# A change to a kernel

A Trainium2 kernel in raw Bass. Each change is traced through the code before it is run; then its result is given, and at the end why.

## The inputs

The reference program's inputs, by name, type and shape:

~~~text
x: float32 [8, 100, 1024]
ctx_2048: float32 [8, 722, 1024]
L0_attn_Wq: float32 [1024, 1024]
L0_attn_Wk: float32 [1024, 1024]
L0_attn_Wv: float32 [1024, 2048]
L0_attn_Wg: float32 [1024, 2048]
L0_attn_Wo: float32 [2048, 1024]
L0_attn_g_norm_weight: float32 [256]
L0_xattn_wq: float32 [1024, 2048]
L0_xattn_wk: float32 [1024, 512]
L0_xattn_wv: float32 [1024, 512]
L0_xattn_wo: float32 [2048, 1024]
L0_xattn_wk_ctx: float32 [1024, 512]
L0_xattn_wv_ctx: float32 [1024, 512]
L0_xattn_q_norm_w: float32 [128]
L0_xattn_k_norm_w: float32 [128]
L0_ffn_w_gate: float32 [4096, 1024]
L0_ffn_w_up: float32 [4096, 1024]
L0_ffn_w_down: float32 [1024, 4096]
~~~

## The kernel

This version passes the check below. Parts that the changes do not touch are left out, as marked.

~~~python
from contextlib import ExitStack
import numpy as np
import concourse.bass as bass
from concourse import mybir
F32 = mybir.dt.float32
F32R = mybir.dt.float32r
ALU = mybir.AluOpType
ACT = mybir.ActivationFunctionType
AX = mybir.AxisListType
ds = bass.ds
P = 128
B, T, D = 8, 100, 1024
NT = B * T
HALF = NT // 2
KT = D // P
RH, RDV = 8, 256
QH_N, KV_N, HD = 16, 4, 128
GRP = QH_N // KV_N
PARTS = ((0, 512), (512, NT))
CTX = 722
KEYS = CTX + T
# ... lines 22 to 26 left out
KEYS_E = -(-KEYS // 4) * 4
# ... lines 28 to 34 left out
U_CTX, U_RET = 0, 8
# ... lines 36 to 54 left out
def split_hi(c, act, u, loop=0, per4=0):
    act.wait_ge(c.raw[(u // 2) % 2], 16 * per4 * loop + 16 * (u // 4 + 1))
    if u >= U_RET + 2:
        act.wait_ge(c.unit_done, 4 * per4 * loop + (u - U_RET - 1))
    act.activation(c.WH[:, u % 2, :], raw_unit(c, u), ACT.Copy).then_inc(c.w_hi, 1)
def split_lo(c, dve, u, loop=0, per4=0):
    dve.wait_ge(c.w_hi, 4 * per4 * loop + (u + 1))
# ... lines 62 to 72 left out
def unit_matmuls(c, pe, slot, bank, xh, xl, before=None, k_first=False):
    halves_first = [(h, k) for h in range(2) for k in range(KT)]
    for h, k in sorted(halves_first, key=lambda hk: hk[1]) if k_first else halves_first:
        cols = slice(*PARTS[h])
# ... lines 77 to 83 left out
        mm = pe.matmul(out, wl, xh[:, k, cols], start=False, stop=(k == KT - 1))
    mm.then_inc(c.unit_done, 1)
def turn_values(c, pe, src, bank, offset, stride):
    for b in range(B):
        at = offset + b * stride
        mm = pe.transpose(c.PS[0:T, bank + at // 512, at % 512:at % 512 + P],
                          src[:, b * T:(b + 1) * T], c.ID[:])
    return mm
# ... lines 92 to 95 left out
def phase_context(c, nc, sem):
    with ExitStack() as ctx:
        sb = lambda name, shape, dt=F32: ctx.enter_context(nc.sbuf_tensor(name, shape, dt))
        KWH, KWL = sb("KWH", [P, KV_N, UNIT], F32R), sb("KWL", [P, KV_N, UNIT], F32R)
        CH, CL = [None, None], [None, None]
# ... lines 101 to 106 left out
        SQ = sb("CSQ", [P, 2, CA])
        SQH, SQL = sb("CSQH", [P, 2, CA], F32R), sb("CSQL", [P, 2, CA], F32R)
        ONE = sb("CONE", [P, P], F32R)
# ... lines 110 to 120 left out
        def gpsimd(pool):
# ... lines 122 to 133 left out
            pool.memset(c.ONES_DV[:], 1.0 / RDV).then_inc(c.made, 1)
            pool.memset(c.EPS5[:], 1e-5).then_inc(c.made, 1)
        def sync(sp):
# ... lines 137 to 177 left out
            sp.wait_ge(chunk_lo, 2 * B + 1)
# ... lines 179 to 234 left out
        def vector(dve):
# ... lines 236 to 296 left out
            for g in range(2):
                dve.wait_ge(first_hi, g + 1)
                k = slice(4 * g, 4 * g + 4)
# ... lines 300 to 308 left out
            with dve.Fori(1, B - 1) as b:
                body(b, False)
            body(B - 1, True)
        def tensor(pe):
            def keys(b, e, h):
# ... lines 314 to 317 left out
                for k in range(KT):
# ... lines 319 to 321 left out
                    mm = pe.matmul(out, wl, CH[e][:, k, 0:w], start=False, stop=(k == KT - 1))
                mm.then_inc(k_raw, 1)
# ... lines 324 to 330 left out
            def values(b, e, t):
# ... lines 332 to 336 left out
                for k in range(KT):
# ... lines 338 to 341 left out
                    mm = pe.matmul(out, ch, vwl[:, k, :], start=False, stop=(k == KT - 1))
                mm.then_inc(v_raw, 1)
            with pe.Fori(0, B) as b:
# ... lines 345 to 403 left out
        return sum(1 if each else KT for each in self.folded[:h])
# ... lines 405 to 456 left out
def half_unit(c, pe, wh, wl, bank, xh, xl, h, before=None):
    cols = slice(h * HALF, (h + 1) * HALF)
    out = c.PS[:, bank, 0:HALF]
    for k in range(KT):
        if before is not None:
            before(k)
        w = slice(k * P, (k + 1) * P)
        pe.matmul(out, wh[:, w], xh[:, k, cols], start=(k == 0), stop=False)
        pe.matmul(out, wh[:, w], xl[:, k, cols], start=False, stop=False)
        mm = pe.matmul(out, wl[:, w], xh[:, k, cols], start=False, stop=(k == KT - 1))
    return mm
def paired_half_units(c, pe, weights, banks, xh, xl, h, before):
    cols = slice(h * HALF, (h + 1) * HALF)
    for k in range(KT):
        before(k)
        w = slice(k * P, (k + 1) * P)
        last = []
        for (wh, wl), bank in zip(weights, banks):
            out = c.PS[:, bank, 0:HALF]
            pe.matmul(out, wh[:, w], xh[:, k, cols], start=(k == 0), stop=False)
            pe.matmul(out, wh[:, w], xl[:, k, cols], start=False, stop=False)
            last.append(pe.matmul(out, wl[:, w], xh[:, k, cols], start=False, stop=(k == KT - 1)))
    return last
def phase_retention(c, nc, sem, before, norm):
    with ExitStack() as ctx:
# ... lines 482 to 487 left out
        SH, SL = sb("SH", [T, NT], F32R), sb("SL", [T, NT], F32R)
        SQ = sb("SQ", [P, 2, NT])
        RS = sb("RS", [P, NT])
        sb("GAP", [P, 184])
        O = [sb("O0", [P, 2, 2, NT], F32R), sb("QK", [P, 2, 2, NT], F32R)]
        VHL = sb("VHL", [P, 2, B * RDV], F32R)
        OR = sb("OR", [P, 2, NT])
        T1 = sb("T1", [P, NT])
        QK = [[O[1][:, n, part, :] for part in range(2)] for n in range(2)]
        VH, VL = (VHL[0:T, part, :].rearrange("p (b n) -> p b n", n=RDV) for part in range(2))
        names = ("turned", "roped", "qk_hi", "qk_lo", "v_hi", "v_lo",
                 "s_raw", "s_masked", "s_hi", "s_lo", "gated", "o_raw", "o_sq", "o_sq_sum", "o_var", "o_ln",
                 "o_rs", "o_gated", "o_normed", "o_hi", "o_lo", "wo_raw", "r_added",
                 "v_kept", "v_turned", "wo_last")
        (turned, roped, qk_hi, qk_lo, v_hi, v_lo, s_raw, s_masked, s_hi, s_lo,
         gated, o_raw, o_sq, o_sq_sum, o_var, o_ln, o_rs, o_gated, o_normed, o_hi, o_lo, wo_raw,
         r_added, v_kept, v_turned, wo_last) = (sem("r_" + n) for n in names)
        R, XH, XL = c.R, c.XH, c.XL
        WV, WO, WG = 2, 4, 6
        WO_BANKS = [(0, 2)[n % 2] for n in range(KT)]
        VT = SQ
        END = RH - 1
        U_OUT = U_V - 4
        OUT_BANKS, HALF_BANKS = (0, 1, 4, 5, 6, 7, 2, 3), (0, 1, 4, 5)
        def end_weights(n, part):
            return VHL[:, part, n * UNIT:(n + 1) * UNIT]
        def unit_no(unit, i, first):
            if first or i is END:
                return U_RET + (0 if first else 54) + (unit - 2 if unit >= WG else unit), 0
            return U_RET + 6 + unit, i - 1
# ... lines 518 to 520 left out
        def sync(sp):
            sp.wait_ge(before.v_raw, 6 * B)
            sp.dma_start(DECAY[:], c.decay).then_inc(c.const_in, 16)
            sp.dma_start(GNW[:], c.gnw).then_inc(c.const_in, 16)
            weight_stream(c, sp, U_RET // 2 + 2, 2 * RH)
        def scalar(act):
            def weights_ahead(unit, i, first):
                u, loop = unit_no(unit, i, first)
                split_hi(c, act, u + 2, loop, 2)
# ... lines 530 to 533 left out
            def end_hi(n):
# ... lines 535 to 538 left out
                else:
                    act.wait_ge(c.unit_done, U_OUT - U_RET + n - 3)
                    act.activation(c.WH[:, n - 2, :], raw_unit(c, u), ACT.Copy).then_inc(c.w_hi, 1)
            def head(i, first):
                end = i is END
                for n in range(2):
                    weights_ahead(n, i, first)
                    act.wait_ge(roped, 2 * i + (n + 1))
                    act.activation(QK[n][0][:], T1[:], ACT.Copy).then_inc(qk_hi, 1)
                for t in range(2):
                    weights_ahead(WV + t, i, first)
                    act.activation(halves(VT[:, t, :]), row800(c, 4 + 2 * t),
                                   ACT.Copy).then_inc(v_kept, 1)
                if not first and not end:
                    weights_ahead(WO, i, first)
                act.wait_ge(v_turned, i + 1)
                act.activation(VH[:].rearrange("p (g b) n -> p g (b n)", b=2),
                               c.PS[0:T, 4:8, :], ACT.Copy).then_inc(v_hi, 1)
                if not first and not end:
                    weights_ahead(WO + 1, i, first)
                act.wait_ge(s_masked, i + 1)
                act.activation(SH[:], SM[:], ACT.Copy).then_inc(s_hi, 1)
                if not end:
                    weights_ahead(WG, i, first)
                else:
                    act.wait_ge(c.unit_done, U_OUT - 1 - U_RET)
                act.activation(halves(G[:, 0, :]), row800(c, 2), ACT.Silu).then_inc(gated, 1)
                act.wait_ge(o_raw, i + 1)
                act.activation(SQ[:].rearrange("p t (h n) -> p (t h) n", h=2),
                               c.PS[:, 4:8, 0:HALF], ACT.Square).then_inc(o_sq, 1)
                if not end:
                    weights_ahead(WG + 1, i, first)
                else:
                    for n in range(3):
                        end_hi(n)
                    act.wait_ge(c.unit_done, U_OUT - U_RET)
                act.activation(halves(G[:, 1, :]), row800(c, 0), ACT.Silu).then_inc(gated, 1)
                if end:
                    end_hi(3)
                act.preload_act_table_set("natural_log_exp_and_others")
                act.wait_ge(o_var, i + 1)
                rsqrt_from(c, act, halves(RS[:]), banks2(c, 2), c.EPS5[:], o_ln,
                           i + 1).then_inc(o_rs, 1)
                for t in range(2):
                    act.wait_ge(o_normed, 2 * i + (t + 1))
                    act.activation(O[end][:, 0, t, :], OR[:, t, :], ACT.Copy).then_inc(o_hi, 1)
            act.wait_ge(c.made, 6)
            head(0, True)
            with act.Fori(1, END) as i:
                head(i, False)
            head(END, False)
# ... lines 590 to 595 left out
        def vector(dve):
            dve.wait_ge(c.made, 6)
            dve.wait_ge(c.const_in, 112)
            cos = c.COS[:].unsqueeze(1).broadcast_to([P, B, T])
            def rope(n, i, first, between):
                dve.wait_ge(c.unit_done, n + 1 if first else 8 * i + (n - 1))
                dve.tensor_tensor(batches(T1[:]), batches800(c, 2 * n), cos, ALU.mult)
                for lo in (0, 64):
                    hi = 64 - lo
                    ins = dve.tensor_tensor(
                        batches(T2[lo:lo + 64]), batches800(c, 2 * n, hi, hi + 64),
                        c.SIN[lo:lo + 64].unsqueeze(1).broadcast_to([64, B, T]), ALU.mult)
                ins.then_inc(turned, 1)
                dve.wait_ge(turned, 2 * i + (n + 1))
                dve.tensor_tensor(T1[:], T1[:], T2[:], ALU.add).then_inc(roped, 1)
                between()
                dve.wait_ge(qk_hi, 2 * i + (n + 1))
                dve.tensor_tensor(QK[n][1][:], T1[:], QK[n][0][:].bitcast(F32),
                                  ALU.subtract).then_inc(qk_lo, 1)
                dve.wait_ge(qk_lo, 2 * i + (n + 1))
            def weights_ahead(unit, i, first):
                u, loop = unit_no(unit, i, first)
                split_lo(c, dve, u + 2, loop, 2)
            def add_output(n, i):
                if n % 4 == 3:
                    dve.wait_ge(c.unit_done, 8 * i + (n // 4 + 3))
                else:
                    dve.wait_ge(wo_raw, 6 * i + (n + 1 - n // 4 - 6))
                dve.tensor_tensor(halves(R[:, n, :]), halves(R[:, n, :]),
                                  row800(c, WO_BANKS[n]), ALU.add).then_inc(r_added, 1)
# ... lines 626 to 631 left out
                                  ALU.subtract).then_inc(c.w_lo, 1)
            def values_lo(v):
                u = U_V + v
                dve.wait_ge(c.w_hi, u + 1)
                dve.tensor_tensor(c.VW[:, v, 1, :], raw_unit(c, u), c.VW[:, v, 0, :].bitcast(F32),
                                  ALU.subtract).then_inc(c.w_lo, 1)
            def add_last(h, n):
                dve.wait_ge(wo_last, KT * h + n + 1)
                r = norm.tile(R, n, h)
                bank = HALF_BANKS[n % 4] if h else OUT_BANKS[n]
                dve.tensor_tensor(r, r, c.PS[:, bank, 0:HALF], ALU.add).then_inc(r_added, 1)
                norm.add_row(dve, h, n, r_added, 8 * END - 8 + KT * h + n + 1)
            def head(i, first):
                end = i is END
                rope(0, i, first, lambda: weights_ahead(0, i, first))
                rope(1, i, first, lambda: weights_ahead(1, i, first))
                for t in range(2):
                    weights_ahead(WV + t, i, first)
                if not first and not end:
                    for n in range(4):
                        add_output(n, i)
                    weights_ahead(WO, i, first)
                dve.wait_ge(v_hi, i + 1)
                dve.tensor_tensor(VL[:].rearrange("p (g b) n -> p g (b n)", b=2),
                                  c.PS[0:T, 4:8, :],
                                  VH[:].bitcast(F32).rearrange("p (g b) n -> p g (b n)", b=2),
                                  ALU.subtract).then_inc(v_lo, 1)
                if not first and not end:
                    for n in range(4, KT):
                        add_output(n, i)
                    weights_ahead(WO + 1, i, first)
                dve.wait_ge(s_raw, i + 1)
                for h in range(2):
                    decay = DECAY[:, ds(i, 1), :].broadcast_to([T, 4, T])
                    ins = dve.tensor_tensor(
                        batches(SM[:, h * HALF:(h + 1) * HALF]),
                        c.PS[0:T, h, 0:HALF].rearrange("p (b t) -> p b t", t=T), decay,
                        ALU.mult)
                ins.then_inc(s_masked, 1)
                dve.wait_ge(s_hi, i + 1)
                dve.tensor_tensor(SL[:], SM[:], SH[:].bitcast(F32),
                                  ALU.subtract).then_inc(s_lo, 1)
                if not end:
                    weights_ahead(WG, i, first)
                dve.wait_ge(o_sq, i + 1)
                dve.tensor_tensor(SQ[:, 0, :], SQ[:, 0, :], SQ[:, 1, :],
                                  ALU.add).then_inc(o_sq_sum, 1)
                if not end:
                    weights_ahead(WG + 1, i, first)
                else:
# ... lines 682 to 688 left out
                if end:
# ... lines 690 to 696 left out
                for t in range(2):
                    dve.wait_ge(o_hi, 2 * i + (t + 1))
                    dve.tensor_tensor(O[end][:, 1, t, :], OR[:, t, :],
                                      O[end][:, 0, t, :].bitcast(F32),
                                      ALU.subtract).then_inc(o_lo, 1)
            head(0, True)
            with dve.Fori(1, END) as i:
                head(i, False)
            head(END, False)
# ... lines 706 to 725 left out
        def tensor(pe):
            def weights(unit, i, first):
                if first or i is END:
                    pe.wait_ge(c.w_lo, unit_no(unit, i, first)[0] + 1)
                else:
                    pe.wait_ge(c.w_lo, 8 * i + (U_RET - 2 + unit + 1))
            def output_tile(bank, part, wh, wl, oh, ol, n, start, stop):
                cols = slice(*part)
                out = c.PS[:, bank, 0:part[1] - part[0]]
                for t in range(2):
                    w = slice(((n % 4) * 2 + t) * P, ((n % 4) * 2 + t + 1) * P)
                    pe.matmul(out, wh[:, w], oh[:, t, cols], start=(start and t == 0), stop=False)
                    pe.matmul(out, wh[:, w], ol[:, t, cols], start=False, stop=False)
                    mm = pe.matmul(out, wl[:, w], oh[:, t, cols], start=False,
                                   stop=(stop and t == 1))
                return mm
            def project_output(i, tiles):
                for n in tiles:
                    if n % 4 == 0:
                        pe.wait_ge(c.w_lo, 8 * i + (U_RET + (n // 4 + 3)))
# ... lines 746 to 751 left out
                    for h in range(2):
                        mm = output_tile(WO_BANKS[n] + h, PARTS[h], c.WH[:, n // 4, :], c.WL[:, n // 4, :],
                                         O[0][:, 0], O[0][:, 1], n, True, True)
                    mm.then_inc(c.unit_done if n % 4 == 3 else wo_raw, 1)
            def project_last():
                def weights_of(n, head):
                    if n < 4:
                        return end_weights(head, 0), end_weights(head, 1)
                    return c.WH[:, head, :], c.WL[:, head, :]
                def tile(bank, h, n, head, start, stop):
                    return output_tile(bank, (h * HALF, (h + 1) * HALF), *weights_of(n, head), O[head][:, 0],
                                       O[head][:, 1], n, start, stop)
# ... lines 764 to 777 left out
                        pe.wait_ge(o_lo, 2 * RH)
                    tile(OUT_BANKS[n], 0, n, 1, False, True).then_inc(wo_last, 1)
                for n in range(KT):
                    if n == 1:
                        norm.take_mean(pe, 0)
                    if n == 4:
                        norm.take_variance(pe, 0)
                    pe.wait_ge(r_added, 8 * END - 8 + (n + 1 if n < 4 else KT + n - 3))
                    mm = tile(HALF_BANKS[n % 4], 1, n, 0, True, False)
                    if n == KT - 1:
                        mm.then_inc(c.unit_done, 4)
                    tile(HALF_BANKS[n % 4], 1, n, 1, False, True).then_inc(wo_last, 1)
            def head(i, first):
                end = i is END
                weights(0, i, first)
                if first:
                    pe.wait_ge(c.made, 6)
                    pe.wait_ge(before.k_out, 4 + 8 * B - 2)
                else:
                    pe.wait_ge(gated, 2 * i)
                unit_matmuls(c, pe, 0, 0, XH, XL,
                             (lambda h, k: pe.wait_ge(c.x_lo, k + 1)) if first else None,
                             k_first=first)
                weights(1, i, first)
                if first:
                    pe.wait_ge(before.k_out, 4 + 8 * B)
                else:
                    pe.wait_ge(o_ln, i)
                unit_matmuls(c, pe, 1, 2, XH, XL)
                if first:
                    pe.wait_ge(before.v_out, 2 + 6 * B)
                    pe.wait_ge(before.k_ln, 2 + 8 * B)
                else:
                    pe.wait_ge(o_gated, i)
                for t in range(2):
                    weights(WV + t, i, first)
                    unit_matmuls(c, pe, t, 4 + 2 * t, XH, XL)
                if not first and not end:
                    project_output(i, range(4))
                pe.wait_ge(v_kept, 2 * i + 2)
                for t in range(2):
                    mm = turn_values(c, pe, VT[:, t, :], 4, t * P, RDV)
                mm.then_inc(v_turned, 1)
                if not first and not end:
                    project_output(i, range(4, KT))
                pe.wait_ge(qk_lo, 2 * i + 2)
                if not first and not end:
                    pe.wait_ge(r_added, 8 * i - 1)
                for b in range(B):
                    out = c.PS[0:T, b // 4, (b % 4) * T:(b % 4 + 1) * T]
                    cols = slice(b * T, (b + 1) * T)
                    (qh, ql), (kh, kl) = QK
                    pe.matmul(out, kh[:, cols], qh[:, cols], start=True, stop=False)
                    pe.matmul(out, kh[:, cols], ql[:, cols], start=False, stop=False)
                    mm = pe.matmul(out, kl[:, cols], qh[:, cols], start=False, stop=True)
                mm.then_inc(s_raw, 1)
                if not first and not end:
                    pe.wait_ge(r_added, 8 * i)
                weights(WG, i, first)
                unit_matmuls(c, pe, 0, 2, XH, XL)
                pe.wait_ge(v_lo, i + 1)
                pe.wait_ge(s_lo, i + 1)
                def weigh(n):
                    t, b = n // B, n % B
                    out = c.PS[:, 4 + 2 * t + b // 4, (b % 4) * T:(b % 4 + 1) * T]
                    cols = slice(b * T, (b + 1) * T)
                    vh, vl = VH[:, b, t * P:(t + 1) * P], VL[:, b, t * P:(t + 1) * P]
                    pe.matmul(out, vh, SH[:, cols], start=True, stop=False)
                    pe.matmul(out, vh, SL[:, cols], start=False, stop=False)
                    mm = pe.matmul(out, vl, SH[:, cols], start=False, stop=True)
                    if n == 2 * B - 1:
                        mm.then_inc(o_raw, 1)
# ... lines 850 to 853 left out
                weights(WG + 1, i, first)
# ... lines 855 to 857 left out
                for h in range(2):
                    mm = pe.matmul(c.PS[:, 2 + h, 0:HALF], c.ONES_DV[:],
                                   SQ[:, 0, h * HALF:(h + 1) * HALF], start=True, stop=True)
                mm.then_inc(o_var, 1)
            head(0, True)
            with pe.Fori(1, END) as i:
                head(i, False)
            head(END, False)
            project_last()
        return sync, scalar, vector, tensor, r_added
def phase_heads(c, nc, sem, before, norm, r_added):
    HEADS = QH_N + KV_N
    TURNS = HEADS // 4
    with ExitStack() as ctx:
        sb = lambda n, shape, dt=F32: ctx.enter_context(nc.sbuf_tensor("h_" + n, shape, dt))
        T1, T2 = sb("T1", [P, 2, NT]), sb("T2", [P, NT])
        SQ, RS = sb("SQ", [P, NT]), sb("RS", [P, 2, NT])
        SQH, SQL = sb("SQH", [P, NT], F32R), sb("SQL", [P, NT], F32R)
        ONE = sb("ONE", [P, P], F32R)
        squared, sq_hi, sq_lo, taken, var, ln, rs, roped, out = (sem("h_" + n) for n in (
            "squared", "sq_hi", "sq_lo", "taken", "var", "ln", "rs", "roped", "out"))
        v_kept, v_turned, v_copied = sem("h_v_kept"), sem("h_v_turned"), sem("h_v_copied")
        stored = c.kv_stored
        VF = c.QX[:, 12 * NT:14 * NT].rearrange("p (s n) -> p s n", s=2)
        VT = c.QX[0:T, 20 * NT - KV_N * B * HD:20 * NT].rearrange("p (v b d) -> p v b d", v=KV_N, b=B)
# ... lines 883 to 888 left out
        def sync(sp):
            weight_stream(c, sp, U_V // 2 + 2, 2)
            for v in range(KV_N):
                sp.wait_ge(v_copied, v + 1)
                for lo, hi, chunk, row in ((0, P - SELF_P, SELF_C, SELF_P),
                                           (P - SELF_P, T, SELF_C + 1, 0)):
                    sp.dma_start(
                        c.vscr[:, v, row:row + hi - lo, chunk, :].rearrange("b p d -> p b d"),
                        VT[lo:hi, v, :, :]).then_inc(stored, 16)
            weight_stream(c, sp, U_V // 2 + 6, 1)
            for v in range(KV_N):
                sp.wait_ge(out, 2 + v + 1)
                sp.dma_start(c.kscr[:, v, :, CTX:KEYS].rearrange("b p t -> p b t"),
# ... lines 902 to 905 left out
            sp.wait_ge(before.k_stored[0], 16 * B + 16)
            sp.wait_ge(before.k_stored[1], 16 * B + 16)
            sp.wait_ge(before.v_stored, 16 * 6 * B)
            sp.dma_start(c.KRAW[:, 0:KEYS], c.kscr[0, 0]).then_inc(c.k_in, 16)
        def tensor(pe):
            def variance(j, i):
                pe.wait_ge(sq_lo, 4 * i + (j + 2))
                pe.wait_ge(ln, 4 * i + (j + 1))
                for h in range(2):
                    bank = c.PS[:, 4 + 2 * (j % 2) + h, 0:HALF]
                    cols = slice(h * HALF, (h + 1) * HALF)
                    pe.matmul(bank, ONE[:], SQH[:, cols], start=True, stop=False)
                    mm = pe.matmul(bank, ONE[:], SQL[:, cols], start=False, stop=True)
                mm.then_inc(var, 1)
            def turned(v):
                pe.wait_ge(v_kept, v + 1)
                turn_values(c, pe, VF[:, v % 2, :], 2 * v, 0, HD).then_inc(v_turned, 1)
            for h in range(2):
# ... lines 924 to 933 left out
                if h == 1:
                    for mm in pair:
                        mm.then_inc(c.unit_done, 1)
                for v in range(2, KV_N):
# ... lines 938 to 943 left out
                    mm = half_unit(c, pe, c.VW[:, v, 0, :], c.VW[:, v, 1, :], 2 * v + h, c.XH,
                                   c.XL, h, between)
                    if h == 1:
                        mm.then_inc(c.unit_done, 1)
                    if h == 1 and v >= 2:
                        turned(v - 2)
            def turn(i, first):
                for j in range(4):
                    pe.wait_ge(taken, 4 * i + (j + 1))
                    if first and j < 2:
                        pe.wait_ge(v_copied, j + 1)
                    pe.wait_ge(c.w_lo, 4 * i + (U_QK + j + 1))
                    unit_matmuls(c, pe, j % 2, 2 * (j % 2), c.XH, c.XL)
                    if first and j < 2:
                        turned(j + 2)
                    if first and j in (1, 2):
                        pe.wait_ge(v_copied, j + 2)
                    if not (first and j == 0):
                        variance((j - 1) % 4, i if j > 0 else i - 1)
            turn(0, True)
            with pe.Fori(1, TURNS) as i:
                turn(i, False)
            variance(3, TURNS - 1)
        def scalar(act, first_keys):
# ... lines 968 to 975 left out
            for v in range(KV_N):
                act.wait_ge(c.unit_done, U_V + v + 1 - U_RET)
                if v >= 2:
                    split_hi(c, act, U_V + v + 2)
                    act.wait_ge(v_turned, v - 1)
                act.activation(halves(VF[:, v % 2, :]), banks2(c, 2 * v),
                               ACT.Copy).then_inc(v_kept, 1)
            act.activation(ONE[:], c.ONES_HD[:], ACT.Copy)
            def turn(i, first):
                for j in range(4):
                    final = i is TURNS - 1 and j == 3
                    if final:
                        act.wait_ge(c.unit_done, U_WO - U_RET)
                    else:
                        split_hi(c, act, U_QK + j + 2, i, 1)
                    act.wait_ge(sq_lo, 4 * i + (j + 1))
                    act.activation(halves(SQ[:]), row800(c, 2 * (j % 2)),
                                   ACT.Square).then_inc(squared, 1)
                    act.wait_ge(squared, 4 * i + (j + 1))
                    act.wait_ge(var, 4 * i + (j + 1))
                    act.activation(SQH[:], SQ[:], ACT.Copy).then_inc(sq_hi, 1)
                    if final:
                        first_keys(act)
                    if not (first and j == 0):
                        root((j - 1) % 4, i if j > 0 else i - 1)
            turn(0, True)
            with act.Fori(1, TURNS - 1) as i:
                turn(i, False)
            turn(TURNS - 1, False)
            root(3, TURNS - 1)
            split_hi(c, act, U_WO + 1)
        def vector(dve, first_keys):
            def finish(j, i):
                dve.wait_ge(roped, 4 * i + (j + 1))
                dve.wait_ge(rs, 4 * i + (j + 1))
                dve.tensor_tensor(c.QX[:, ds(4 * NT * i + j * NT, NT)], T1[:, j % 2, :],
# ... lines 1012 to 1019 left out
            def copy_value(v):
                dve.wait_ge(v_turned, v + 1)
                dve.tensor_copy(VT[:, v].rearrange("p (g b) d -> p g (b d)", g=2),
# ... lines 1023 to 1031 left out
            def turn(i, first):
                for j in range(4):
                    final = i is TURNS - 1 and j == 3
                    if not final:
                        split_lo(c, dve, U_QK + j + 2, i, 1)
                    if first and j < 2:
                        copy_value(j + 2)
                    dve.wait_ge(squared, 4 * i + (j + 1))
                    by_batch = lambda ap: ap.rearrange("p (b t) -> p b t", t=T)
                    dve.scalar_tensor_tensor(
                        out=by_batch(T1[:, j % 2, :]), in0=batches800(c, 2 * (j % 2)),
                        scalar=c.NW[:, ds(4 * i + j, 1)],
                        in1=c.COS[:].unsqueeze(1).broadcast_to([P, B, T]), op0=ALU.mult,
                        op1=ALU.mult)
                    if final:
                        square_lo(j, i)
                        first_keys(dve)
                    for lo in (0, 64):
                        hi = 64 - lo
                        ins = dve.scalar_tensor_tensor(
                            out=by_batch(T2[lo:lo + 64]),
                            in0=batches800(c, 2 * (j % 2), hi, hi + 64),
                            scalar=c.NW[lo:lo + 64, ds(4 * i + (HEADS + j), 1)],
                            in1=c.SIN[lo:lo + 64].unsqueeze(1).broadcast_to([64, B, T]),
                            op0=ALU.mult, op1=ALU.mult)
                    ins.then_inc(taken, 1)
                    dve.wait_ge(taken, 4 * i + (j + 3))
                    dve.tensor_tensor(T1[:, j % 2, :], T1[:, j % 2, :], T2[:],
                                      ALU.add).then_inc(roped, 1)
                    if not final:
                        square_lo(j, i)
                    if first and j == 0:
                        dve.wait_ge(roped, 1)
                    else:
                        finish((j - 1) % 4, i if j > 0 else i - 1)
                        dve.wait_ge(out, 4 * i + (j + 2))
            turn(0, True)
            with dve.Fori(1, TURNS - 2) as i:
                turn(i, False)
            dve.wait_ge(stored, 16 * KV_STORES)
            turn(TURNS - 2, False)
            turn(TURNS - 1, False)
# ... lines 1074 to 1077 left out
def phase_attention(c, nc, sem_of):
    with ExitStack() as ctx:
# ... lines 1080 to 1083 left out
        STAGES = B * KV_N
# ... lines 1085 to 1088 left out
        KRAW, k_in = c.KRAW, c.k_in
# ... lines 1090 to 1099 left out
        KHL = room(2, KEYS_E)
        VHL = room(2, KC * HD)
        EHL = room(RING, GT)
        QHL = room(2, GT)
        MASK, SAME = (room(1, n)[0][0:T, 0, :] for n in (KEYS_E - CTX, T))
        (v_in, tables, k_hi, k_lo, v_hi, v_lo, q_hi, q_lo, s_raw, maxed, exped, inverted, diag,
         t_raw, e_hi, e_lo, weighed, spread_raw, spread, o_out, zeroed) = (sem(n) for n in (
             "v_in", "tables", "k_hi", "k_lo", "v_hi", "v_lo", "q_hi", "q_lo", "s_raw", "maxed",
# ... lines 1108 to 1112 left out
        def query_view(b, v):
            return qx[:, KV_N + GRP * v:KV_N + GRP * (v + 1), ds(b * T, T)]
# ... lines 1115 to 1132 left out
        def every_batch(eng, body):
            body(0, True, False)
            with eng.Fori(1, B - 1) as b:
                body(b, False, False)
            body(B - 1, False, True)
# ... lines 1138 to 1143 left out
        def gpsimd(pool, heads_done):
            pool.wait_ge(heads_done.out, 2 + 1)
            pool.memset(KRAW[:, KEYS:KEYS_E], 0.0).then_inc(zeroed, 1)
# ... lines 1147 to 1151 left out
                    pool.wait_ge(spread_raw, 4 * b + v)
                pool.tensor_tensor(heads(DG[:]), c.ID[0:T, 0:T].unsqueeze(1)
                                   .broadcast_to([T, GRP, T]),
                                   INV[:, v % 2, :].unsqueeze(2).broadcast_to([T, GRP, T]),
                                   ALU.mult).then_inc(diag, 1)
            def body(b, first, last):
                for v in range(KV_N):
                    diagonal(b, v)
            every_batch(pool, body)
        def sync(sp, heads_done):
            def load_keys(b, v):
                sp.wait_ge(k_lo, 4 * b + v)
                sp.dma_start(KRAW[:, 0:KEYS], c.kscr[ds(b, 1), v].rearrange("a p t -> (a p) t")
                             ).then_inc(k_in, 16)
            def load_values(b, v, first=False):
                if not first:
                    sp.wait_ge(v_lo, 4 * b + v)
                sp.dma_start(VRAW[:, 0:KC - 1, :], c.vscr[ds(b, 1), v, :, 0:KC - 1, :]
                             .rearrange("a p k d -> (a p) k d")).then_inc(v_in, 16)
                sp.dma_start(VRAW[0:LASTC, KC - 1, :], c.vscr[ds(b, 1), v, 0:LASTC, KC - 1, :]
                             .rearrange("a p d -> (a p) d")).then_inc(v_in, 16)
            load_keys(0, 1)
            sp.wait_ge(heads_done.out, 2 + QH_N + KV_N)
            sp.wait_ge(zeroed, 2)
            load_values(0, 0, True)
            def body(b, first, last):
                for v in range(KV_N):
                    if (nxt := after(b, v, 2, last)) is not None:
                        load_keys(*nxt)
                    if (nxt := after(b, v, 1, last)) is not None:
                        load_values(*nxt)
            every_batch(sp, body)
        def tensor(pe, heads_done):
            def scores(b, v, j):
                if j == 0:
                    pe.wait_ge(k_lo, 4 * b + (v + 1))
                    pe.wait_ge(q_lo, 4 * b + (v + 1))
                pe.wait_ge(exped, 16 * b + (4 * v + j + 1))
                kh, kl = (x[:, v % 2, :].rearrange("p (g n) -> p g n", g=2) for x in KHL)
                qh, ql = (x[:, v % 2, j * T:(j + 1) * T] for x in QHL)
                out = score_banks(j)
                for x, (q, key) in enumerate(((qh, kh), (qh, kl), (ql, kh))):
                    for g in range(2):
                        pe.matmul(out[:, g, :], q, key[:, g, :], start=(x == 0),
                                  stop=(x == 2 and g == 0), skip_group_check=True)
                pe.matmul(out[:, 1, HK - (KEYS_E - CTX):HK], SAME, MASK, start=False, stop=True,
                          skip_group_check=True).then_inc(s_raw, 1)
            def turn(b, v, k):
                if k == 0:
                    pe.wait_ge(exped, 16 * b + (4 * v + 4 + 2))
                if k in (2, 3, 4):
                    pe.wait_ge(e_lo, 28 * b + (KC * v + k + 1))
                for j in range(GRP):
                    mm = pe.transpose(c.PS[0:rows[k], turn_bank(v, k), j * T:(j + 1) * T],
                                      E[:, slot(v, j), k * P:k * P + rows[k]], c.ID[0:T, 0:T])
                mm.then_inc(t_raw, 1)
# ... lines 1208 to 1224 left out
            def body(b, first, last):
                for v in range(KV_N):
                    nxt = after(b, v, 1, last)
                    def ahead(j):
                        if nxt is not None:
                            scores(*nxt, j)
                    ahead(0)
                    turn(b, v, 0)
                    turn(b, v, 1)
                    ahead(1)
                    spread_inverse(b, v)
                    turn(b, v, 2)
                    turn(b, v, 3)
                    weigh(b, v, 0)
                    ahead(2)
                    turn(b, v, 4)
# ... lines 1241 to 1243 left out
                    turn(b, v, 5)
                    weigh(b, v, 4)
                    turn(b, v, 6)
# ... lines 1247 to 1252 left out
            for j in range(GRP):
                if j == 1:
                    pe.wait_ge(heads_done.taken, 2 + heads_done.all)
                scores(0, 0, j)
            every_batch(pe, body)
        def keys_hi(act, b, v):
            act.wait_ge(k_in, 64 * b + 16 * (v + 1))
            act.activation(KHL[0][:, v % 2, :], KRAW[:], ACT.Copy).then_inc(k_hi, 1)
# ... lines 1261 to 1263 left out
        def keys_lo(dve, b, v):
            dve.wait_ge(k_hi, 4 * b + (v + 1))
            dve.tensor_tensor(KHL[1][:, v % 2, :], KRAW[:], KHL[0][:, v % 2, :].bitcast(F32),
# ... lines 1267 to 1272 left out
        def first_high(act):
            act.wait_ge(c.unit_done, U_WO - U_RET)
# ... lines 1275 to 1282 left out
        def scalar(act, heads_done):
# ... lines 1284 to 1302 left out
            def body(b, first, last):
                for v in range(KV_N):
                    nxt, second = after(b, v, 1, last), after(b, v, 2, last)
                    def ahead(j):
                        if nxt is not None:
                            exponentials(*nxt, j)
                    if second is not None:
# ... lines 1310 to 1312 left out
                    if second is not None:
# ... lines 1314 to 1319 left out
                    if nxt is not None:
# ... lines 1321 to 1340 left out
        def vector(dve, heads_done):
# ... lines 1342 to 1346 left out
            def maximum(b, v, j):
                dve.wait_ge(s_raw, 16 * b + (4 * v + j + 1))
# ... lines 1349 to 1359 left out
            def body(b, first, last):
                for v in range(KV_N):
                    nxt, second = after(b, v, 1, last), after(b, v, 2, last)
                    prev = before(b, v, first)
                    def ahead(j):
                        if nxt is not None:
                            maximum(*nxt, j)
                    if prev is not None:
# ... lines 1368 to 1374 left out
                    if second is not None:
# ... lines 1376 to 1378 left out
                    if second is not None:
# ... lines 1380 to 1384 left out
                    if nxt is not None:
# ... lines 1386 to 1399 left out
        done.last_output = lambda dve: output(dve, B - 1, KV_N - 1)
        done.first_high, done.first_low = first_high, first_low
        return prepare, gpsimd, sync, scalar, vector, tensor, done
def phase_tail(c, nc, sem_of, attention):
    LAST = CHUNKS - 1
    PER = ENTRIES
    QUAD = KT // 2
    with ExitStack() as ctx:
# ... lines 1408 to 1411 left out
        def below(words, *tiles):
            with ExitStack() as room:
                out = []
                for n, (gap, *shape) in enumerate(tiles):
                    if gap:
                        room.enter_context(nc.sbuf_tensor(f"{words}_gap{n}", [P, gap], F32))
# ... lines 1418 to 1441 left out
        HH, HL = (x.rearrange("p (k t) -> p k t", k=KT) for x in (hh, hl))
        def operand(j, h):
            k, cols = slice(QUAD * j, QUAD * (j + 1)), slice(h * HALF, (h + 1) * HALF)
            return c.XH[:, k, cols], c.XL[:, k, cols]
# ... lines 1446 to 1491 left out
        def sync(sp):
# ... lines 1493 to 1504 left out
            for h in range(2):
                for k in range(0, KT, 2):
                    sp.wait_ge(final.normed, KT * h + k + 2)
                    cols = slice(h * HALF, (h + 1) * HALF)
                    sp.dma_start(c.out[:, k:k + 2, cols],
                                 c.R[:, k:k + 2, cols]).then_inc(stored, 16)
            sp.wait_ge(stored, 16 * KT)
        def tensor(pe):
# ... lines 1513 to 1521 left out
            for i in range(2 * KT):
# ... lines 1523 to 1532 left out
                half_unit(c, pe, c.WH[:, i % 2, :], c.WL[:, i % 2, :], 2 * (i % 4), c.XL,
                          q_lo[:, KV_N + KT:], i // KT, between).then_inc(c.unit_done, 1)
# ... lines 1535 to 1547 left out
            for mm in paired_half_units(c, pe, [first_weights(j) for j in range(2)], (1, 3), c.XH,
                                        c.XL, 1, second_half):
                mm.then_inc(c.unit_done, 1)
            for j in (2, 3):
                half_unit(c, pe, *first_weights(j), 2 * j + 1, c.XH, c.XL,
                          1).then_inc(c.unit_done, 1)
            def product(t, b, p, first):
# ... lines 1555 to 1586 left out
                for k in range(QUAD):
# ... lines 1588 to 1592 left out
                    mm = pe.matmul(out, wl, high[:, k, :], start=False, stop=(k == QUAD - 1),
                                   skip_group_check=True)
                mm.then_inc(f_done, 1)
# ... lines 1596 to 1605 left out
            def down(t):
                for n in range(KT):
# ... lines 1608 to 1611 left out
                    for h, i in steps:
# ... lines 1613 to 1615 left out
                        cols = slice(*PARTS[h])
# ... lines 1617 to 1621 left out
                        mm = pe.matmul(out, wl, HH[:, k, cols], start=False, stop=(i == KT - 1))
                    mm.then_inc(f_done, 2)
            def down_by_halves(t):
                for n in range(2 * KT):
# ... lines 1626 to 1629 left out
                    cols = slice(h * HALF, (h + 1) * HALF)
                    out = c.PS[:, down_bank(n), 0:HALF]
                    for i in range(KT):
# ... lines 1633 to 1642 left out
                        mm = pe.matmul(out, wl, HH[:, k, cols], start=False, stop=(i == KT - 1))
                    mm.then_inc(f_done, 2)
# ... lines 1645 to 1655 left out
        def scalar(act):
# ... lines 1657 to 1686 left out
            def side_hi(n):
                act.wait_ge(t_sum, n)
                if n == 4:
                    act.wait_ge(c.unit_done, U_FFN + 4 - U_RET)
                act.activation(side(n)[0], (F1 if n % 2 else F2)[:], ACT.Copy).then_inc(t_hi, 1)
            def product_hi(t, b, p, own):
                e = PRODUCTS * b + p
                if own is not None:
                    act.wait_ge(own, U_FFN + 2 - U_RET)
# ... lines 1696 to 1742 left out
            def chunk(t, first, last):
                if first:
# ... lines 1745 to 1747 left out
                    act.wait_ge(c.unit_done, U_FFN + 1 - U_RET)
                    act.activation(halves(G[:, 0, :]), banks2(c, 0), ACT.Silu).then_inc(gated, 1)
                    product_hi(0, 2, 1, c.unit_done)
                    act.wait_ge(c.unit_done, U_FFN + 2 - U_RET)
# ... lines 1752 to 1801 left out
        def vector(dve):
            def attention_lo(k, q):
                dve.wait_ge(x_hi, k + 1 if q is None else 4 * q + (k + 1))
# ... lines 1805 to 1812 left out
            with dve.Fori(0, 2) as q:
                for j in range(4):
                    split_lo(c, dve, U_WO + j + 2, q, 1)
                    dve.wait_ge(c.unit_done, 4 * q + (U_WO + j + 1 - U_RET))
# ... lines 1817 to 1821 left out
            for i in range(2 * KT):
                h, n = divmod(i, KT)
                dve.wait_ge(c.unit_done, U_WO1 + i + 1 - U_RET)
# ... lines 1825 to 1976 left out
            def first_couple(e):
                dve.wait_ge(gated, e + 1)
                dve.wait_ge(c.unit_done, U_FFN + 2 + e + 1 - U_RET)
# ... lines 1980 to 2084 left out
def decoder_layer(nc, c):
    with ExitStack() as ctx:
        sb = lambda n, shape, dt=F32: ctx.enter_context(nc.sbuf_tensor(n, shape, dt))
        sem = lambda n: ctx.enter_context(nc.semaphore(n))
        c.PS = ctx.enter_context(nc.psum_tensor("PS", [P, 8, 512], F32))
# ... lines 2090 to 2093 left out
        c.w_hi, c.w_lo, c.unit_done = sem("w_hi"), sem("w_lo"), sem("unit_done")
# ... lines 2095 to 2099 left out
        with ExitStack() as held:
# ... lines 2101 to 2108 left out
            c.XH, c.XL = sb("XH", [P, KT, NT], F32R), sb("XL", [P, KT, NT], F32R)
            with ExitStack() as room:
                c.VW = room.enter_context(nc.sbuf_tensor("VW", [P, KV_N, 2, UNIT], F32R))
            hold = lambda n, shape: held.enter_context(nc.sbuf_tensor(n, shape, F32))
            c.kv_stored, c.k_in = own("kv_stored"), own("a_k_in")
            with ExitStack() as room:
                room.enter_context(nc.sbuf_tensor("n_below", [P, 18688], F32))
# ... lines 2116 to 2218 left out
def kernel(**inputs):
# ... lines 2220 to 2223 left out
    turn = lambda w: np.concatenate([w[HD // 2:], w[:HD // 2]])
# ... lines 2225 to 2239 left out
    c.kscr = nc.dram_tensor("keys_scratch", (B, KV_N, P, KEYS), F32, kind="Internal").ap()
# ... lines 2241 to 2244 left out
~~~

## The check

Each version is built for the chip and then run in the instruction-level simulator with its race detector on. The run must end, and the outputs must be finite and agree with the reference within bounds. A version can fail by a data race, a semaphore race, a deadlock, NaN or inf, wrong values, a read of memory that it has not written, or a refusal by the build. The simulator fills memory that was never written with NaN and refuses most reads of bytes that still belong to an earlier tile.

## Change 1, to the kernel above

~~~diff
--- before.py
+++ after.py
@@ -1161,7 +1161,7 @@
         def sync(sp, heads_done):
             def load_keys(b, v):
                 sp.wait_ge(k_lo, 4 * b + v)
-                sp.dma_start(KRAW[:, 0:KEYS], c.kscr[ds(b, 1), v].rearrange("a p t -> (a p) t")
+                sp.dma_start(KHL[0][:, v % 2, 0:KEYS].bitcast(F32), c.kscr[ds(b, 1), v].rearrange("a p t -> (a p) t")
                              ).then_inc(k_in, 16)
             def load_values(b, v, first=False):
                 if not first:
~~~

### Trace

1. The diff has one hunk, in `load_keys` of `phase_attention`'s `sync`. The destination of the key load changes from `KRAW[:, 0:KEYS]` to `KHL[0][:, v % 2, 0:KEYS].bitcast(F32)`. The source, the wait `k_lo >= 4 * b + v` and the increment `k_in` by 16 stay. Buffers touched: KRAW (no longer written here) and KHL[0], slots 0 and 1.

2. Shape and legality. KEYS = 722 + 100 = 822 and KEYS_E = 824, so a KHL slot of 824 words holds 822. The partition is dim 0, with one contiguous run of 3288 bytes. The bitcast makes source and destination both F32, so the DMA on the sync queue does no cast. P is 128 on both sides. The operand is legal.

3. Who writes KRAW now? `phase_heads` issues `sp.dma_start(c.KRAW[:, 0:KEYS], c.kscr[0, 0])` once, and the pool's memset writes `KRAW[:, KEYS:KEYS_E]`. No other printed line writes it. `keys_hi` still does `act.activation(KHL[0][:, v % 2, :], KRAW[:], ACT.Copy)`, and `keys_lo` still subtracts from `KRAW[:]`. KRAW is fully written, so no NaN comes from here, but it holds keys of (0,0) for ever.

4. First trips by value. Stage (0,0): `k_in >= 16`, KRAW = kscr[0,0], slot 0 is right. Stage (0,1): the DMA waits `k_lo >= 1` and puts kscr[0,1] in slot 1. `keys_hi(0,1)` waits `k_in >= 32`, then overwrites all 824 words of slot 1 with the old KRAW. The loaded keys are lost. Stage (0,2), middle (3,1) and last (7,3) do the same: every stage after the first scores against keys of batch 0, head 0. Left to finish, the output is finite and wrong.

5. Does the DMA race with `keys_hi` on the slot it fills? For (b,v) the wait is `k_in >= 64 * b + 16 * (v + 1)`: the loads are chained through k_lo, so one is in flight at a time and the full 16 has landed. That pair is ordered.

6. Does it race with `keys_lo` reading the same slot two stages back? `load_keys(0,2)` waits `k_lo >= 2`, which needs the subtractions of stages 0 and 1, both complete. This pair is ordered as well.

7. Does it race with TensorE? `scores(b, v, j)` reads `KHL[0][:, v % 2, :]` for j = 0..3. The old load touched KRAW only, whose readers are ACT and DVE, both covered by k_lo. The new write into slot v % 2 needs scores of stage v-2 finished, and k_lo says nothing of PE. Take `load_keys(0,2)` into slot 0. On the sync queue the waits before it are `heads_done.out >= 22`, `zeroed >= 2` and `k_lo >= 2`. The load_values DMAs are not waited for. None counts `s_raw`. Meanwhile PE runs scores(0,0,1..3) on slot 0 after `heads_done.taken >= 2 + heads_done.all`.

8. Could `k_lo >= 2` imply s_raw indirectly? It would if DVE issued `keys_lo(0,1)` after `maximum(0,0,3)`, or ACT issued its hi copy after the exponentials of (0,0). The prologue lines are left out. `keys_hi` of the second stage sits in the body, so stage 1's keys belong before the body of (0,0).

9. Middle trip. For linear stage s, the body works on s, PE makes scores of s+1 through `ahead(0..3)`, and `second` prepares keys of s+2. The freed condition for the old layout is only that scores(s) are done, since s+2 shares slot s % 2. As soon as k_lo counts s+2, the sync queue starts the load of s+3 into slot (s+1) % 2, which scores(s+1, j) are reading in that same body. In both engines `if second is not None` blocks come before the closing `if nxt` block, so the keys of s+2 appear to be split before the last scores of s+1 are consumed. The exact places of the calls are not printed. A DMA write would then overlap PE reads with no semaphore between them.

10. `load_keys(0,1)` goes before the `heads_done.out` wait, into slot 1. Whether that room overlays live heads-phase data rests on unprinted lines; `first_high` waits `unit_done` before slot 0, and k_lo >= 1 follows that.

11. Weighing: the stale keys of step 4 are certain but show only in the final comparison. The unordered DMA write against the matmul reads of steps 7 and 9 would be met earlier, in the first attention stages, and the detector stops there. The forecast is a data race on KHL[0], with wrong values as the fallback should the hidden order cover every read.

Verdict before the run: it fails with a data race (chance of passing: 2 in 100).

### Result

The version failed with a data race.

~~~text
RaceCondition: Single-core race (core 0)
WRITE(XH) without proper synchronization with prior op READ(XH) which is PE instruction #7916, but this WRITE is only synchronized with PE instructions through #7911. The current op is SDMA packets on HWDGE queue of SP (qSPDynamicHW) engines 0,1,2,3,4,5,6,7,8,9,10,11,12,13,14,15 (#163 on engine 0).
Prior Instruction I-9911 :  PE Matmult out=[dt.float32@PS_set+1024:[[4096, 100], [1, 412]]] in=[dt.float32r@XH_set:[[6400, 128], [1, 412]], dt.float32r@XL_set+5340:[[6400, 128], [1, 100]]] start_tensor_calc=False stop_tensor_calc=True tile_size=(128, 128) tile_position=(0, 0) 
Current Instruction I-413 :  SP DMACopy wait:S[a_k_lo]>=2 out=[dt.float32@XH_set:[[6400, 128], [1, 822]]] in=[dt.float32@keys_scratch_set+210432:[[822, 128], [1, 822]]] queue=qSPDynamicHW mode=Copy oob_is_err=True cce_op=AluOpType.bypass single_packet=False ant_dge_precooked=True  update:S[a_k_in]+=16
~~~

## Trying a fix

Step 7 found it: SP `DMACopy` I-413, waiting only on `a_k_lo>=2`, is `load_keys(0, 2)`; PE #7916 still reads slot 0. The load needs `s_raw`. Step 4's overwritten keys need mending too: split in place, low parts in `KHL[0]`, high in `KHL[1]`.

~~~diff
--- before.py
+++ after.py
@@ -1162,4 +1162,5 @@
             def load_keys(b, v):
                 sp.wait_ge(k_lo, 4 * b + v)
+                sp.wait_ge(s_raw, 16 * b + (4 * v - 4))
                 sp.dma_start(KHL[0][:, v % 2, 0:KEYS].bitcast(F32), c.kscr[ds(b, 1), v].rearrange("a p t -> (a p) t")
                              ).then_inc(k_in, 16)
@@ -1188,5 +1189,5 @@
                     pe.wait_ge(q_lo, 4 * b + (v + 1))
                 pe.wait_ge(exped, 16 * b + (4 * v + j + 1))
-                kh, kl = (x[:, v % 2, :].rearrange("p (g n) -> p g n", g=2) for x in KHL)
+                kl, kh = (x[:, v % 2, :].rearrange("p (g n) -> p g n", g=2) for x in KHL)
                 qh, ql = (x[:, v % 2, j * T:(j + 1) * T] for x in QHL)
                 out = score_banks(j)
@@ -1256,7 +1257,11 @@
                 scores(0, 0, j)
             every_batch(pe, body)
+        def first_stage(b, v):
+            return isinstance(b, int) and b == 0 and v == 0
+        def raw_keys(b, v):
+            return KRAW[:] if first_stage(b, v) else KHL[0][:, v % 2, :].bitcast(F32)
         def keys_hi(act, b, v):
             act.wait_ge(k_in, 64 * b + 16 * (v + 1))
-            act.activation(KHL[0][:, v % 2, :], KRAW[:], ACT.Copy).then_inc(k_hi, 1)
+            act.activation(KHL[1][:, v % 2, :], raw_keys(b, v), ACT.Copy).then_inc(k_hi, 1)
         def queries_hi(act, b, v):
             act.activation(heads(QHL[0][:, v % 2, :]), query_view(b, v), ACT.Copy,
@@ -1264,5 +1269,7 @@
         def keys_lo(dve, b, v):
             dve.wait_ge(k_hi, 4 * b + (v + 1))
-            dve.tensor_tensor(KHL[1][:, v % 2, :], KRAW[:], KHL[0][:, v % 2, :].bitcast(F32),
+            if first_stage(b, v):
+                dve.tensor_copy(KHL[0][:, 1, KEYS:KEYS_E], KRAW[:, KEYS:KEYS_E])
+            dve.tensor_tensor(KHL[0][:, v % 2, :], raw_keys(b, v), KHL[1][:, v % 2, :].bitcast(F32),
                               ALU.subtract).then_inc(k_lo, 1)
         def queries_lo(dve, b, v):
~~~

Before stage s loads, `s_raw >= 4 * s - 4` counts every score through stage s-2, so its slot is free. `load_keys(0, 1)` waits for zero and `load_keys(0, 2)` for four. Stage (0,0) still comes from KRAW; the copied zeros make slot 1's two pad columns defined, and slot 0 keeps its own. The risks are left-out uses of `KHL`, likely none, and the delay of `load_values` behind the new wait, which should form no cycle. Chance of passing: 82 in 100.

The patched version passed the check.

The pass bears out the mends for the race and for the key values together; none of the four hunks ran alone, nor was the patched version run on a chip. The patch cures the fault and keeps direct loading from stage (0,1) on. It gives up loading a key stage before the scores two stages back have finished; `load_values` queues behind that wait.

## Why change 1 failed

The rule, from the code and the message, is that a sync-queue load's write to a slot must be ordered after the slot's last reads on every compute engine, by its own wait or through a chain of other waits. While the destination was KRAW, `k_lo` covered both readers, `keys_hi` and `keys_lo`.

The second rule is that the raw words must outlive the split: the subtraction needs both the raw keys and their high part, so both steps must read the raw keys where the load puts them, and the high part may not replace the raw words before the subtraction.

A chip would be harmed too: engines synchronise only through semaphores, and the stale keys alone give wrong scores on any schedule (not run).

The trace in hindsight. Step 7 decided it; step 4 found a second fault, apart from the race. Steps 8 and 9 rested on left-out lines for where the key splits fall among the score reads. The result settles that doubt for `load_keys(0,2)`: the indirect order reaches only PE #7911, short of #7916. Step 7's remark that `k_lo` "says nothing of PE" was therefore too broad. Some order with PE does exist, and if #7916 is the fifth matmul of `scores(0, 0, 3)` and the numbers count matmuls in turn, #7911 ends `scores(0, 0, 2)`, so only the j = 3 reads were exposed. The middle trips of step 9 were not reached in the failing run. That run also shows that KHL[0] slot 0 overlays XH. On step 10, the patched version still sends `load_keys(0,1)` to slot 1 after `k_lo >= 1`, and its run raised no fault there. The stale keys of step 4 never showed in a run of their own, since the race stopped the failing one; the patched version splits each loaded slot in place.

To carry over. When a DMA's destination is moved from a staging buffer to the operand buffer behind it, list the new buffer's readers on every engine and check that the DMA's old wait orders the write after their reads, directly or through other waits. Check also that the copy out of the staging buffer does not still run and overwrite the load.
